# A change to a kernel

A Trainium2 kernel in Tile for eight cores. Each change is traced through the code before it is run; then its result is given, and at the end why.

## The inputs

From the reference program:

~~~python
kernel_name = 'mk_adaln_d2_jaxref_r8_3ee3b4'
~~~

The reference program's inputs, by name, type and shape, before any split over the cores:

~~~text
L0_attn_x: bfloat16 [1, 2048, 256]
L0_attn_Wq: bfloat16 [256, 256]
L0_attn_bq: bfloat16 [256]
L0_attn_Wk: bfloat16 [256, 256]
L0_attn_bk: bfloat16 [256]
L0_attn_Wv: bfloat16 [256, 256]
L0_attn_bv: bfloat16 [256]
L0_ffn_router_w: bfloat16 [8, 256]
L0_ffn_gate_w: bfloat16 [8, 256, 176]
L0_ffn_up_w: bfloat16 [8, 256, 176]
L0_ffn_down_w: bfloat16 [8, 176, 256]
L0_ffn_s_gate_w: bfloat16 [256, 352]
L0_ffn_s_gate_b: bfloat16 [352]
L0_ffn_s_up_w: bfloat16 [256, 352]
L0_ffn_s_up_b: bfloat16 [352]
L0_ffn_s_down_w: bfloat16 [352, 256]
L0_ffn_s_down_b: bfloat16 [256]
L0_c: bfloat16 [1, 256]
L0_wmod: bfloat16 [256, 1536]
L1_attn_A_l: bfloat16 [32, 32]
L1_attn_r_l: bfloat16 [1]
L1_attn_B_l: bfloat16 [32, 32]
L1_attn_C_l: bfloat16 [32, 32]
L1_ffn_weight: bfloat16 [256, 256]
L1_ffn_bias: bfloat16 [256]
L1_c: bfloat16 [1, 256]
L1_wmod: bfloat16 [256, 1536]
~~~

## The kernel

This version passes the check below. Parts that the changes do not touch are left out, as marked.

~~~python
import numpy as np
import concourse.bass as bass
import concourse.tile as tile
from concourse import mybir
F32 = mybir.dt.float32
BF = mybir.dt.bfloat16
ALU = mybir.AluOpType
ACT = mybir.ActivationFunctionType
AX = mybir.AxisListType
ET = mybir.EngineType
LIMIT = float((4 * 64) ** 2)
P = 128
CORES = [list(range(8))]
def input_shard_spec():
    return {"L0_attn_x": (None, ("core_a", "core_b", "hbm"), None)}
class K:
    def __init__(self, tc, ins, outs):
        self.tc, self.nc, self.ins, self.out = tc, tc.nc, ins, outs[0]
    def early_loads(self):
        nc, ins, w = self.nc, self.ins, self.w
        warm = w.tile([P, 1], F32, name="warm")
        nc.vector.memset(warm[:], 0.0)
        self.xt = w.tile([P, 2, 256], BF, name="xt")
        nc.sync.dma_start(out=self.xt[:], in_=ins["L0_attn_x"][0].rearrange("(s p) f -> p s f", p=P))
        self.wmod = [w.tile([P, 2, 1536], BF, name=f"wmod{l}") for l in range(2)]
        self.wm = [ins[f"L{l}_wmod"].rearrange("(k p) f -> p k f", p=P) for l in range(2)]
        self.c = [w.tile([P, 2], BF, name=f"c{l}") for l in range(2)]
# ... lines 28 to 30 left out
        def wload(name, key):
            t = w.tile([P, 2, 256], BF, name=name)
            nc.sync.dma_start(out=t[:], in_=ins[key].rearrange("(k p) f -> p k f", p=P))
            return t
        def col(key):
            t = w.tile([P, 2], BF, name=key + "_c")
            nc.sync.dma_start(out=t[:], in_=ins[key].rearrange("(k p) -> p k", p=P))
            return t
# ... lines 39 to 42 left out
        self.mhalf = w.tile([P, 2], F32, name="mhalf")
        nc.gpsimd.memset(self.mhalf[:], -0.5)
        self.ones = w.tile([P, P], BF, name="ones")
        nc.gpsimd.memset(self.ones[:], 1.0)
        self.idb = w.tile([P, P], BF, name="idb")
        nc.gpsimd.affine_select(out=self.idb[:], in_=self.ones[:], pattern=[[1, P]], compare_op=ALU.is_equal, fill=0.0, base=0, channel_multiplier=-1)
        junk = self.op.tile([P, 512], F32, tag="O", name="junk")
        for _ in range(34):
            nc.tensor.matmul(out=junk[:, 0:128], lhsT=self.ones[:], rhs=self.ones[:], start=True, stop=True)
        d = w.tile([P, 2, 4], BF, name="m4d")
        nc.gpsimd.affine_select(out=d[:], in_=self.ones[:, 0:8].rearrange("p (a i) -> p a i", a=2), pattern=[[-64, 2], [-16, 4]], compare_op=ALU.is_ge, fill=0.0, base=0, channel_multiplier=1)
        e = w.tile([P, 2, 4], BF, name="m4e")
        nc.gpsimd.affine_select(out=e[:], in_=d[:], pattern=[[64, 2], [16, 4]], compare_op=ALU.is_ge, fill=0.0, base=15, channel_multiplier=-1)
        m4 = w.tile([P, 4], BF, name="m4s")
        nc.gpsimd.tensor_tensor(out=m4[:], in0=e[:, 0, :], in1=e[:, 1, :], op=ALU.add)
        self.m4 = w.tile([P, 4, P], BF, name="m4")
        nc.vector.tensor_copy(out=self.m4[:], in_=m4[:].unsqueeze(2).to_broadcast([P, 4, P]))
        self.vk = w.tile([P, 2, 273], BF, name="vk")
        nc.gpsimd.memset(self.vk[:], 1.0)
        self.vmine = self.vk[:, :, 0:272].rearrange("p t (h d) -> p t h d", h=16)
        hd = w.tile([P, 8], BF, name="hd0")
        nc.gpsimd.affine_select(out=hd[:], in_=self.ones[:, 0:8], pattern=[[-16, 8]], compare_op=ALU.is_ge, fill=0.0, base=0, channel_multiplier=1)
        self.heads = w.tile([P, 8], BF, name="heads")
        nc.gpsimd.affine_select(out=self.heads[:], in_=hd[:], pattern=[[16, 8]], compare_op=ALU.is_ge, fill=0.0, base=15, channel_multiplier=-1)
        self.bkb, self.bqb = bk, bq
    def mid_loads(self):
        nc, ins, w = self.nc, self.ins, self.w
        nc.sync.dma_start(out=self.wmod[0][:, :, 512:1536], in_=self.wm[0][:, :, 512:1536])
        self.bv_r = self.row("L0_attn_bv")
        nc.sync.dma_start(out=self.c[1][:], in_=ins["L1_c"][0].rearrange("(k p) -> p k", p=P))
        self.rw = w.tile([8, 256], BF, name="rw")
        nc.sync.dma_start(out=self.rw[:], in_=ins["L0_ffn_router_w"][:, :])
    def row(self, key, n=256):
        t = self.w.tile([P, n], BF, name=key + "_r")
        self.nc.sync.dma_start(out=t[:], in_=self.ins[key].rearrange("(o f) -> o f", o=1).to_broadcast([P, n]))
        return t
    def late_loads(self):
        nc, ins, w = self.nc, self.ins, self.w
# ... lines 81 to 83 left out
        self.abc = w.tile([32, 3, 32], BF, name="abc")
# ... lines 85 to 87 left out
        self.fw = w.tile([P, 2, 256], BF, name="fw")
# ... lines 89 to 95 left out
        self.sel = w.tile([8, 11, P], BF, name="sel")
# ... lines 97 to 100 left out
        self.flag = w.tile([P, 1], F32, name="flag")
        nc.sync.dma_start(out=self.flag[:], in_=fld[bass.ds(self.pid, 1), :].rearrange("o p -> p o"))
        nc.sync.dma_start(out=self.gw[:, :, 1408:1760], in_=ins["L0_ffn_s_gate_w"].rearrange("(k p) i -> p k i", p=P))
        nc.sync.dma_start(out=self.uw[:, :, 1408:1760], in_=ins["L0_ffn_s_up_w"].rearrange("(k p) i -> p k i", p=P))
        nc.sync.dma_start(out=self.sb[0:1, 0, 0:352], in_=ins["L0_ffn_s_gate_b"].rearrange("(o f) -> o f", o=1))
        nc.sync.dma_start(out=self.sb[0:1, 1, 0:352], in_=ins["L0_ffn_s_up_b"].rearrange("(o f) -> o f", o=1))
        gw = ins["L0_ffn_gate_w"].rearrange("e (k p) i -> p k e i", p=P)
        uw = ins["L0_ffn_up_w"].rearrange("e (k p) i -> p k e i", p=P)
        for k in range(2):
            nc.sync.dma_start(out=self.gw[:, k, 0:1408].rearrange("p (e i) -> p e i", e=8), in_=gw[:, k])
            nc.sync.dma_start(out=self.uw[:, k, 0:1408].rearrange("p (e i) -> p e i", e=8), in_=uw[:, k])
    def dw_load(self):
        nc, ins = self.nc, self.ins
        nc.sync.dma_start(out=self.dw[:, 0:11, :], in_=ins["L0_ffn_down_w"].rearrange("e i f -> (e i) f").rearrange("(c p) f -> p c f", p=P))
        sd = ins["L0_ffn_s_down_w"]
        nc.sync.dma_start(out=self.dw[:, 11:13, :], in_=sd[0:256, :].rearrange("(c p) f -> p c f", p=P))
        nc.sync.dma_start(out=self.dw[0:96, 13, :], in_=sd[256:352, :])
    def pads(self):
        nc, w = self.nc, self.w
        self.gw = w.tile([P, 2, 1792], BF, name="gw")
        self.uw = w.tile([P, 2, 1792], BF, name="uw")
        self.dw = w.tile([P, 14, 256], BF, name="dw")
        self.sb = w.tile([P, 2, 384], BF, name="sbias")
        nc.gpsimd.memset(self.sb[:], 0.0)
        nc.gpsimd.memset(self.gw[:, :, 1760:1792], 0.0)
        nc.gpsimd.memset(self.uw[:, :, 1760:1792], 0.0)
        nc.gpsimd.memset(self.dw[96:128, 13, :], 0.0)
        self.idf = w.tile([P, P], F32, name="idf")
        nc.gpsimd.tensor_copy(out=self.idf[:], in_=self.idb[:])
        self.cb = [w.tile([P, 14, P], BF, name=f"cb{T}") for T in range(2)]
        for T in range(2):
            nc.gpsimd.memset(self.cb[T][:, 11:14, :], 0.5)
    def mod_prep(self, l):
        nc, w = self.nc, self.w
        c = self.c[l]
        th = w.tile([P, 2], F32, name=f"mt{l}")
        nc.scalar.activation(out=th[:], in_=c[:], func=ACT.Tanh, scale=0.5)
        nc.gpsimd.tensor_scalar(out=th[:], in0=th[:], scalar1=1.0, scalar2=0.5, op0=ALU.add, op1=ALU.mult)
        s = w.tile([P, 2], F32, name=f"ms{l}")
        nc.gpsimd.tensor_tensor(out=s[:], in0=th[:], in1=c[:], op=ALU.mult)
        hl = w.tile([P, 2, 2], BF, name=f"mhl{l}")
        nc.gpsimd.tensor_copy(out=hl[:, :, 0], in_=s[:])
        nc.gpsimd.tensor_tensor(out=hl[:, :, 1], in0=s[:], in1=hl[:, :, 0], op=ALU.subtract)
        return hl
    def mod_cols(self, l, hl, blocks, name):
        nc, w = self.nc, self.w
        n = len(blocks)
        ps = self.misc([P, n, 2, 2], F32)
        for i, b in enumerate(blocks):
            for f in range(2):
# ... lines 151 to 153 left out
        o = w.tile([P, n, 2], F32, name=name)
# ... lines 155 to 157 left out
    def mod_bcast(self, l, hl):
        nc, w = self.nc, self.w
        hb = w.tile([P, 2, 2, P], BF, name=f"mhb{l}")
        nc.gpsimd.tensor_copy(out=hb[:], in_=hl[:].unsqueeze(3).to_broadcast([P, 2, 2, P]))
        return hb
    def mod_row(self, l, hb, b, nm, lo=True):
        nc, w = self.nc, self.w
        ps = self.misc([P, 256], F32)
        o = w.tile([P, 256], F32, name=nm)
        self.rows[nm] = o
# ... lines 168 to 177 left out
    def clamp_gate(self, t, name):
        nc, w = self.nc, self.w
        s = w.tile(list(t.shape), F32, name=name + "_s")
        nc.vector.tensor_scalar(out=s[:], in0=t, scalar1=0.0, scalar2=2.0, op0=ALU.is_ge, op1=ALU.mult)
        m = w.tile(list(t.shape), F32, name=name + "_m")
        nc.vector.scalar_tensor_tensor(out=m[:], in0=t, scalar=-1.0, in1=t, op0=ALU.mult, op1=ALU.max)
        nc.vector.tensor_scalar(out=m[:], in0=m[:], scalar1=0.25, scalar2=None, op0=ALU.max)
        o = w.tile(list(t.shape), F32, name=name)
        nc.vector.scalar_tensor_tensor(out=o[:], in0=s[:], scalar=-1.0, in1=m[:], op0=ALU.add, op1=ALU.mult)
        return o
    def stats(self, tiles, tag):
        nc, s = self.nc, self.s
        n = len(tiles)
        st = s.tile([P, n, 6], F32, tag=tag + "st", name=tag + "st")
        mv = s.tile([P, n, 2], F32, tag=tag + "mv", name=tag + "mv")
        for i in range(n):
            nc.vector.bn_stats(out=st[:, i, :], in_=tiles[i])
            nc.vector.bn_aggr(out=mv[:, i, :], in_=st[:, i, :])
        return mv, self.rstd(mv, n, tag)
    def rstd(self, mv, n, tag):
        nc, s = self.nc, self.s
        rs = s.tile([P, n], F32, tag=tag + "rs", name=tag + "rs")
        ve = s.tile([P, n], F32, tag=tag + "ve", name=tag + "ve")
        nc.vector.tensor_scalar(out=ve[:], in0=mv[:, :, 1], scalar1=1e-5, scalar2=None, op0=ALU.add)
        nc.gpsimd.tensor_tensor(out=rs[:], in0=ve[:], in1=self.mhalf[:, 0:n], op=ALU.pow)
        return rs
    def norm(self, out, in_, mv, rs, i):
        self.nc.vector.tensor_scalar(out=out, in0=in_, scalar1=mv[:, i, 0:1], scalar2=rs[:, i:i + 1], op0=ALU.subtract, op1=ALU.mult)
    def misc(self, shape, dt):
        return self.mp.tile(shape, dt, tag="m", name="misc")
    def big(self, shape, dt):
        return self.gp.tile(shape, dt, tag="g", name="big") if self.tail else self.sp.tile(shape, dt, tag="S", name="big")
    def prep(self):
        nc, s, w = self.nc, self.s, self.w
        self.xn = w.tile([P, 2, 256], BF, name="xn")
# ... lines 213 to 215 left out
        self.bk = w.tile([P, 2], F32, name="bkf")
        nc.gpsimd.tensor_copy(out=self.bk[:], in_=self.bkb[:])
        self.bq = w.tile([P, 2], F32, name="bqf")
        nc.gpsimd.tensor_copy(out=self.bq[:], in_=self.bqb[:])
        pt = [self.big([P, 256], BF) for _ in range(2)]
        for i in range(2):
            self.norm(self.xn[:, i, :], self.xt[:, i, :], mv, rs, i)
            for c in range(2):
                nc.tensor.transpose(out=pt[c][:, i * P:(i + 1) * P], in_=self.xn[:, i, c * P:(c + 1) * P], identity=self.idb[:])
        hT = w.tile([P, 2, 256], BF, name="hT")
        nc.vector.tensor_scalar(out=hT[:, 0, :], in0=pt[0][:], scalar1=m0c[:, 1, 0:1], scalar2=m0c[:, 0, 0:1], op0=ALU.mult, op1=ALU.add)
        nc.scalar.activation(out=hT[:, 1, :], in_=pt[1][:], func=ACT.Identity, scale=m0c[:, 1, 1:2], bias=m0c[:, 0, 1:2])
        self.kmine = w.tile([P, 2, 2, P], BF, name="kmine")
        qt = w.tile([P, 2, 256], BF, name="qt")
        self.Q = [[w.tile([P, 4, P], BF, name=f"Q{T}{c}") for c in range(2)] for T in range(2)]
        def proj(ps, wt, fo):
            for k in range(2):
                nc.tensor.matmul(out=ps, lhsT=wt[:, k, fo * P:(fo + 1) * P], rhs=hT[:, k, :], start=(k == 0), stop=(k == 1))
        def expand(eng, T, c):
            eng.tensor_tensor(out=self.Q[T][c][:], in0=qt[:, c, T * P:(T + 1) * P].unsqueeze(1).to_broadcast([P, 4, P]),
                              in1=self.m4[:], op=ALU.mult)
        pk = [self.misc([P, 256], F32) for _ in range(2)]
        pq = [self.op.tile([P, 512], F32, tag="O", name="pq") for _ in range(2)]
        for fo in range(2):
# ... lines 240 to 245 left out
        def values():
            for t in range(2):
                pv = self.misc([P, 256], F32)
                for k in range(2):
                    nc.tensor.matmul(out=pv[:], lhsT=hT[:, k, t * P:(t + 1) * P], rhs=self.wv[:, k, :], start=(k == 0), stop=(k == 1))
                nc.vector.tensor_copy(out=self.vmine[:, t, :, 0:16], in_=pv[:].rearrange("p (h d) -> p h d", d=16))
        def norms(t, out):
            sq = s.tile([P, 2, 256], BF, tag="sq", name="sq")
            nc.vector.tensor_tensor(out=sq[:] if t is qt else sq[:].rearrange("p c (j t) -> p j c t", j=2), in0=t[:], in1=t[:], op=ALU.mult)
            yield
            ps = self.misc([8, 2, 256], F32)
            for c in range(2):
                nc.tensor.matmul(out=ps[:, c, :], lhsT=self.heads[:], rhs=sq[:, c, :], start=True, stop=True)
            nc.vector.tensor_reduce(out=out, in_=ps[:], axis=AX.X, op=ALU.max)
        def rest():
# ... lines 261 to 271 left out
            self.qm = w.tile([8, 2], F32, name="qmax")
# ... lines 273 to 279 left out
    def exchange(self):
        nc, w, tc = self.nc, self.w, self.tc
        self.ek = w.tile([P, 8, 512], BF, name="ek")
        self.ev = w.tile([P, 8, 546], BF, name="ev")
        self.every = w.tile([32, 8, 256], BF, name="every")
        self.evo = [w.tile([P, 8, 256], BF, name=f"evo{T}") for T in range(2)]
        self.ccx = tc.collective(replica_groups=CORES, shared_outs=[self.ek[:], self.ev[:], self.every[:], self.evo[0][:], self.evo[1][:]], sems=5)
        cc = self.cc = self.ccx.__enter__()
        self.bcast(0, self.ek, self.kmine[:].rearrange("p j c t -> p (j c t)"))
        self.values()
    def own_slot(self):
        nc = self.nc
        nc.sync.dma_start(out=self.ek[:, bass.ds(self.pid, 1), :], in_=self.ek[:, 7:8, :])
        nc.sync.dma_start(out=self.ev[:, bass.ds(self.pid, 1), :], in_=self.ev[:, 7:8, :])
    def kv(self, slot, j):
        if slot < 0:
            return (lambda c: self.kmine[:, j, c, :]), (lambda h: self.vmine[:, j, h, :])
        kk = self.ek[:, slot, :].rearrange("p (j c t) -> p j c t", j=2, c=2)
        vv = self.ev[:, slot, :].rearrange("p (j d) -> p j d", j=2)[:, :, 0:272].rearrange("p j (h d) -> p j h d", h=16)
        return (lambda c: kk[:, j, c, :]), (lambda h: vv[:, j, h, :])
    def scores(self, st):
        nc, T, c = self.nc, st["T"], st["c"]
        kf, st["vf"] = self.kv(st["slot"], st["j"])
        S = st["S"] = self.sp.tile([P, 8, P], F32, tag="S", name="S")
        for n in (2, 4) if self.idle else (4,):
            for i in range(2):
                rows = slice(64 * i, 64 * i + 64)
                nc.tensor.matmul(out=S[:, 4 * i:4 * i + n, :], lhsT=kf(c)[rows], rhs=self.Q[T][c][rows, 0:n, :], start=True, stop=True, skip_group_check=True)
    def exp(self, st):
        pe = st["pe"] = self.s.tile([P, 8, P], BF, tag="pexp", name="pexp", bufs=4)
        self.nc.scalar.activation(out=pe[:], in_=st["S"][:], func=ACT.Exp, scale=0.25)
    def av(self, st):
        nc, T, c = self.nc, st["T"], st["c"]
        if st["first"]:
            self.O[T] = self.op.tile([P, 512], F32, tag="O", name="O")
        O = self.O[T][:, 0:272].rearrange("p (h d) -> p h d", h=16)
        for i in range(8):
            nc.tensor.matmul(out=O[:, 8 * c + i, :], lhsT=st["pe"][:, i, :], rhs=st["vf"](8 * c + i),
                             start=(st["first"] and i == 0), stop=st["last"], skip_group_check=True)
        if st["last"]:
            if T == 1:
# ... lines 321 to 325 left out
    def pump(self):
        self.cols = 0
        for g in list(self.bg):
            if g[1] > 1:
                g[1] -= 1
                continue
            try:
                g[1] = next(g[0]) or 1
            except StopIteration:
                self.bg.remove(g)
        self.idle = self.cols < 200
    def attention(self, steps):
# ... lines 338 to 340 left out
        for i in range(n):
# ... lines 342 to 358 left out
            if nxt:
                self.exp(nxt)
        self.spin(2, False)
        self.av(steps[-1])
    def bound(self):
        nc, s, w = self.nc, self.s, self.w
        km = s.tile([8, 2], F32, tag="km", name="km")
# ... lines 366 to 368 left out
        kx = s.tile([8, 1], F32, tag="kx", name="kx")
        nc.vector.tensor_reduce(out=kx[:], in_=km[:], axis=AX.X, op=ALU.max)
        yield 2
        px = self.misc([1, 8], F32)
        nc.tensor.transpose(out=px[:], in_=kx[:], identity=self.idf[0:8, 0:8])
        mx = s.tile([1, 1], F32, tag="kmx", name="kmx")
        nc.vector.tensor_reduce(out=mx[:], in_=px[:], axis=AX.X, op=ALU.max)
        flag = w.tile([1, 1], mybir.dt.int32, name="unsafe")
# ... lines 377 to 379 left out
    def guard(self, pending):
        nc, s, w, tc = self.nc, self.s, self.w, self.tc
        rv, self.unsafe = self.unsafe, None
        with tc.If(rv > 0):
            nc.vector.tensor_copy(out=self.ek[:, 7, :], in_=self.kmine[:].rearrange("p j c t -> p (j c t)"))
            nc.vector.tensor_copy(out=self.ev[:, 7, :], in_=self.vk[:].rearrange("p j d -> p (j d)"))
            mx = w.tile([P, 2, 2, 2, 4, P], BF, name="gmx")
            acc = s.tile([P, 2, 272], F32, tag="hid", name="gacc")
# ... lines 388 to 392 left out
            def fetch(n):
                kc = s.tile([P, 2, P], BF, tag="uc2", name="gkc")
                nc.gpsimd.tensor_copy(out=kc[:], in_=ek[:, bass.ds(n, 1), :].rearrange("p o (c t) -> p (o c) t", c=2))
                return kc
            def scores(kc, T, c, g):
                S = self.misc([P, 4, P], F32)
                rows = slice(64 * g, 64 * g + 64)
                nc.tensor.matmul(out=S[:], lhsT=kc[rows, c, :], rhs=self.Q[T][c][rows, :, :], start=True, stop=True)
                return S
            with tc.For_i(0, 16) as n:
                kc = fetch(n)
                for T, c, g in combos:
                    S = scores(kc, T, c, g)
                    nc.vector.tensor_tensor(out=mx[:, T, c, g], in0=S[:], in1=mx[:, T, c, g], op=ALU.max)
            for T, c, g in combos:
                row = s.tile([1, 4, P], BF, tag="sg4", name="grow")
                nc.gpsimd.tensor_reduce(out=row[:], in_=mx[:, T, c, g], axis=AX.C, op=ALU.max)
                pb = self.misc([P, 4, P], F32)
                nc.tensor.matmul(out=pb[:], lhsT=self.ones[0:1, :], rhs=row[:], start=True, stop=True)
                nc.vector.tensor_copy(out=mx[:, T, c, g], in_=pb[:])
            with tc.For_i(0, 16) as n:
                kc = fetch(n)
                vc = s.tile([P, 16, 17], BF, tag="gvc", name="gvc", bufs=1)
                nc.gpsimd.tensor_copy(out=vc[:].rearrange("p h d -> p (h d)"), in_=ev[:, bass.ds(n, 1), 0:272].rearrange("p o d -> p (o d)"))
                for T, c, g in combos:
                    S = scores(kc, T, c, g)
                    pf = s.tile([P, 4, P], F32, tag="th4", name="gpf")
                    nc.vector.tensor_tensor(out=pf[:], in0=S[:], in1=mx[:, T, c, g], op=ALU.subtract)
                    pe = s.tile([P, 4, P], BF, tag="sg4", name="gpe")
                    nc.scalar.activation(out=pe[:], in_=pf[:], func=ACT.Exp, scale=0.25)
                    po = self.misc([P, 4, 17], F32)
                    h = 8 * c + 4 * g
                    for i in range(4):
                        nc.tensor.matmul(out=po[:, i, :], lhsT=pe[:, i, :], rhs=vc[:, h + i, :], start=True, stop=True)
                    a = acc[:, T, 17 * h:17 * h + 68]
                    nc.vector.tensor_tensor(out=a, in0=a, in1=po[:].rearrange("p h d -> p (h d)"), op=ALU.add)
            for T in range(2):
                O = acc[:, T, :].rearrange("p (h d) -> p h d", h=16)
                rec = s.tile([P, 16], F32, tag="rec16", name="grec")
                nc.vector.reciprocal(out=rec[:], in_=O[:, :, 16])
                t = s.tile([P, 16, 16], F32, tag="att16", name="gatt")
# ... lines 434 to 446 left out
    def a(self):
        next(self.first, None)
    def finish_half(self, T, c):
        nc, s, w = self.nc, self.s, self.w
        O = self.O[T][:, 0:272].rearrange("p (h d) -> p h d", h=16)
        if c != 1:
            self.x1[T] = w.tile([P, 256], F32, name=f"x1_{T}")
            self.st1[T] = w.tile([P, 1 if c is None else 2, 6], F32, name=f"st1_{T}")
# ... lines 455 to 457 left out
        rec = s.tile([P, n], F32, tag=f"rec{n}", name="rec")
        nc.vector.reciprocal(out=rec[:], in_=O[:, hs, 16])
        t = s.tile([P, n, 16], F32, tag=f"att{n}", name="att")
# ... lines 461 to 465 left out
    def ffn(self, T, tail):
# ... lines 467 to 469 left out
        mv = s.tile([P, 1, 2], F32, tag="fmv", name="fmv")
        nc.vector.bn_aggr(out=mv[:, 0, :], in_=self.st1[T][:])
        rs = self.rstd(mv, 1, "f")
        if tail:
            self.a()
        xn = s.tile([P, 256], F32, tag="fxn", name="fxn")
        self.norm(xn[:], x1[:], mv, rs, 0)
        x1s = w.tile([P, 256], F32, name=f"x1s_{T}")
        if tail:
            self.spin(11, False)
        else:
            nc.gpsimd.tensor_tensor(out=x1s[:], in0=x1[:], in1=self.R3[:], op=ALU.add)
            yield 4
        pt = [self.misc([P, P], F32) for _ in range(2)]
        hf = s.tile([P, 2, P], F32, tag="hf", name="hf")
        hb = s.tile([P, 2, P], BF, tag="hb", name="hb")
        self.cols += 256
        for c in range(2):
            nc.tensor.transpose(out=pt[c][:], in_=xn[:, c * P:(c + 1) * P], identity=self.idf[:])
        for c in range(2):
            sc, bi = self.m0c2[:, 1, c:c + 1], self.m0c2[:, 0, c:c + 1]
            if tail and c == 1:
                nc.scalar.activation(out=hf[:, c, :], in_=pt[c][:], func=ACT.Identity, scale=sc, bias=bi)
            else:
                nc.vector.tensor_scalar(out=hf[:, c, :], in0=pt[c][:], scalar1=sc, scalar2=bi, op0=ALU.mult, op1=ALU.add)
            if tail:
                nc.vector.tensor_copy(out=hb[:, c, :], in_=hf[:, c, :])
        if tail:
            self.spin(3)
            self.a()
            nc.gpsimd.tensor_tensor(out=x1s[:], in0=x1[:], in1=self.R3[:], op=ALU.add)
        else:
            nc.vector.tensor_copy(out=hb[:], in_=hf[:])
            yield 2
        hid = s.tile([P, 14, P], BF, tag="hid", name="hid")
        cn = s.tile([P, 8], F32, tag="cn", name="cn")
        cb = self.cb[T]
        def logits():
            pl = self.misc([P, 8], F32)
            self.cols += 256
            for c in range(2):
                nc.tensor.matmul(out=pl[:], lhsT=hf[:, c, :], rhs=self.rT[:, c, :], start=(c == 0), stop=(c == 1))
            return pl
        def route(pl):
            lg = s.tile([P, 8], F32, tag="lg", name="lg")
            nc.vector.tensor_copy(out=lg[:], in_=pl[:])
            mx = s.tile([P, 8], F32, tag="mx", name="mx")
            nc.vector.max(out=mx[:], in_=lg[:])
            dl = s.tile([P, 8], F32, tag="dl", name="dl")
            nc.vector.tensor_scalar(out=dl[:], in0=lg[:], scalar1=mx[:, 0:1], scalar2=None, op0=ALU.subtract)
            return lg, mx, dl
        def route2(lg, mx, dl):
            el = s.tile([P, 8], F32, tag="el", name="el")
            nc.scalar.activation(out=el[:], in_=dl[:], func=ACT.Exp)
            ce = s.tile([P, 8], F32, tag="ce", name="ce")
            den = s.tile([P, 1], F32, tag="den", name="den")
            nc.vector.scalar_tensor_tensor(out=ce[:], in0=lg[:], scalar=mx[:, 1:2], in1=el[:], op0=ALU.is_ge, op1=ALU.mult, accum_out=den[:])
            rd = s.tile([P, 1], F32, tag="rd", name="rd")
            nc.vector.reciprocal(out=rd[:], in_=den[:])
            nc.vector.tensor_scalar(out=cn[:], in0=ce[:], scalar1=rd[:], scalar2=None, op0=ALU.mult)
        def route_t():
            pc = self.misc([8, P], F32)[:] if tail else self.op.tile([8, 512], F32, tag="O", name="pc")[:, 0:P]
            nc.tensor.transpose(out=pc, in_=cn[:], identity=self.idf[:])
            cT = s.tile([8, P], BF, tag="cT", name="cT")
            nc.vector.tensor_copy(out=cT[:], in_=pc)
            return cT
        def select(a, n, cT):
            pb = self.misc([P, n, P], F32) if tail else self.op.tile([P, 4, P], F32, tag="O", name="pb")[:, 0:n, :]
            for j in range(n):
                nc.tensor.matmul(out=pb[:, j, :], lhsT=self.sel[:, a + j, :], rhs=cT[:], start=True, stop=True)
            if tail:
                return pb
            nc.vector.tensor_copy(out=cb[:, a:a + n, :], in_=pb)
        def scale(a, n, pb):
            nc.scalar.copy(out=cb[:, a:a + n, :], in_=pb[:])
            nc.vector.tensor_tensor(out=hid[:, a:a + n, :], in0=hid[:, a:a + n, :], in1=cb[:, a:a + n, :], op=ALU.mult)
        def gate_up(ch, pg, pu, halves=(0, 1)):
            sh = ch >= 11
            self.cols += 256 * len(halves)
            for u in halves:
                wt, ps = ((self.gw, pg), (self.uw, pu))[u]
                for k in range(2):
                    nc.tensor.matmul(out=ps, lhsT=wt[:, k, ch * P:(ch + 1) * P], rhs=hb[:, k, :], start=(k == 0), stop=(k == 1 and not sh))
                if sh:
                    nc.tensor.matmul(out=ps, lhsT=self.sb[:, u, (ch - 11) * P:(ch - 10) * P], rhs=self.ones[:], start=False, stop=True)
        def act(a, n, pg, pu, between=None):
            m = 4 if tail else 2
            th = s.tile([P, n, P], F32, tag=f"th{m}", name="th")
            nc.scalar.activation(out=th[:], in_=pg, func=ACT.Tanh, scale=0.5)
            uc = s.tile([P, n, P], BF, tag=f"uc{m}", name="uc")
            if tail:
                nc.scalar.copy(out=uc[:], in_=pu)
            sg = s.tile([P, n, P], BF, tag=f"sg{m}", name="sg")
            nc.vector.scalar_tensor_tensor(out=sg[:], in0=th[:], scalar=1.0, in1=pg, op0=ALU.add, op1=ALU.mult)
            if between:
                between()
            if tail and a == 11:
                nc.vector.scalar_tensor_tensor(out=hid[:, a:a + n, :], in0=sg[:], scalar=0.5, in1=uc[:], op0=ALU.mult, op1=ALU.mult)
            elif tail:
                nc.vector.tensor_tensor(out=hid[:, a:a + n, :], in0=sg[:], in1=uc[:], op=ALU.mult)
            else:
                nc.vector.tensor_tensor(out=uc[:], in0=sg[:], in1=pu, op=ALU.mult)
                nc.gpsimd.tensor_tensor(out=hid[:, a:a + n, :], in0=uc[:], in1=cb[:, a:a + n, :], op=ALU.mult)
        def down(pd, ch, i):
            self.cols += 256
            nc.tensor.matmul(out=pd, lhsT=hid[:, ch, :], rhs=self.dw[:, ch, :], start=(i == 0), stop=(i == 13))
        pd = self.op.tile([P, 512], F32, tag="O", name="pd")[:, 0:256] if tail else None
        if tail:
            done, cts = 0, []
            def group(a, n):
                pg, pu = self.big([P, 4, P], F32), self.big([P, 4, P], F32)
                for u in range(2):
                    for j in range(n):
                        gate_up(a + j, pg[:, j, :], pu[:, j, :], (u,))
                return pg[:, 0:n, :], pu[:, 0:n, :]
            def down_group(a, n):
                nonlocal done
                for ch in range(a, a + n):
                    down(pd, ch, done)
                    done += 1
            pl = logits()
            g11 = group(11, 3)
            route2(*route(pl))
            g0 = group(0, 4)
            act(11, 3, *g11, between=lambda: cts.append(route_t()))
            (cT,) = cts
            pb = select(0, 4, cT)
            act(0, 4, *g0)
            scale(0, 4, pb)
            g4 = group(4, 4)
            down_group(11, 3)
            self.a()
            self.spin(1)
            pb = select(4, 4, cT)
            act(4, 4, *g4)
            scale(4, 4, pb)
            g8 = group(8, 3)
            self.a()
            down_group(0, 4)
            self.spin(2)
            pb = select(8, 3, cT)
            act(8, 3, *g8)
            self.a()
            scale(8, 3, pb)
            self.a()
            down_group(4, 4)
            down_group(8, 3)
            self.spin(1)
        else:
            tiles = {}
            def chunk(ch):
                a = ch - ch % 2
                if ch % 2 == 0:
                    tiles[a] = self.misc([P, 2, 2, P], F32)
                gate_up(ch, tiles[a][:, 0, ch % 2, :], tiles[a][:, 1, ch % 2, :])
            def pair(a):
                act(a, 2, tiles[a][:, 0], tiles[a][:, 1])
            chunk(12)
            yield 1
            rt = route(logits())
            yield 1
            chunk(13)
            yield 1
            route2(*rt)
            pair(12)
            chunk(0)
            yield 1
            chunk(1)
            cT = route_t()
            yield 1
            chunk(2)
            select(0, 4, cT)
            yield 1
            pair(0)
            chunk(3)
            yield 1
            chunk(4)
            select(4, 4, cT)
            yield 1
            pair(2)
            chunk(5)
            yield 1
            chunk(6)
            select(8, 3, cT)
            yield 1
            pair(4)
            chunk(7)
            yield 1
            chunk(8)
            yield 1
            pair(6)
            chunk(9)
            yield 1
            chunk(10)
            yield 1
            pair(8)
            chunk(11)
            yield 1
            pd = self.op.tile([P, 512], F32, tag="O", name="pd")[:, 0:256]
            order = [12, 13] + list(range(12))
            for i, ch in enumerate(order):
                down(pd, ch, i)
                if i == 1:
                    pair(10)
                if i == 5:
                    pc = self.misc([P, 2, 256], F32)
                    self.cols += 1024
                    for k in range(2):
                        for c in range(2):
                            nc.tensor.matmul(out=pc[:, k, :], lhsT=self.m1b[:, k, c, :], rhs=self.bw[:, c, :], start=(c == 0), stop=(c == 1))
                    self.R4s = w.tile([P, 256], F32, name="R4s")
                    self.C4 = w.tile([P, 256], F32, name="C4")
                    nc.vector.tensor_tensor(out=self.R4s[:], in0=pc[:, 0, :], in1=self.R4[:], op=ALU.add)
                    nc.vector.tensor_copy(out=self.C4[:], in_=pc[:, 1, :])
                if i % 3 == 1:
                    yield 1
            self.a_down = True
            while not self.tail:
                yield 1
        x2 = w.tile([P, 256], F32, name=f"x2_{T}")
        nc.vector.tensor_tensor(out=x2[:], in0=pd, in1=x1s[:], op=ALU.add)
        if T == 0:
            yield from self.mix_first(x2)
        else:
            self.mix_rest(x2)
    def mix_first(self, x2):
        nc, s, w = self.nc, self.s, self.w
        mv, rs = self.stats([x2[:]], "f")
        yield 1
        xn = s.tile([P, 256], BF, tag="fxm", name="fxm")
        self.norm(xn[:], x2[:], mv, rs, 0)
        hm = s.tile([P, 256], F32, tag="hm", name="hm")
        nc.gpsimd.tensor_tensor(out=hm[:], in0=xn[:], in1=self.cap1[:], op=ALU.mult)
        h3 = w.tile([P, 256], BF, name="h3")
        nc.gpsimd.tensor_tensor(out=h3[:], in0=hm[:], in1=self.sa1[:], op=ALU.add)
        self.bcast(2, self.every, h3[0:32, :])
        yield 1
        b3 = w.tile([P, 256], F32, name="b3_0")
        xg = s.tile([P, 256], F32, tag="fxg", name="fxg")
        nc.gpsimd.tensor_tensor(out=b3[:], in0=x2[:], in1=self.G2[:], op=ALU.add)
        nc.gpsimd.tensor_tensor(out=xg[:], in0=xn[:], in1=self.G1[:], op=ALU.mult)
        nc.gpsimd.tensor_tensor(out=b3[:], in0=b3[:], in1=xg[:], op=ALU.add)
        mh = w.tile([P, 2, P], BF, name="mh")
        pm = self.misc([P, 2, P], F32)
        for c in range(2):
            nc.tensor.matmul(out=pm[:, c, :], lhsT=h3[:, c * P:(c + 1) * P], rhs=self.MT[:], start=True, stop=True)
        nc.scalar.copy(out=mh[:], in_=pm[:])
        uw = s.tile([32, 2, 256], BF, tag="uw32", name="uw32")
        pu = self.misc([32, 2, 256], F32)
        for i in range(2):
            nc.tensor.matmul(out=pu[:, i, :], lhsT=self.abcT[:, 1 + i, :], rhs=self.every[:, 0, :], start=True, stop=True)
        nc.vector.tensor_copy(out=uw[:], in_=pu[:])
        yield 1
        att = w.tile([P, 2, 256], BF, name="att1")
        attr = self.attr = w.tile([P, 2, 256], BF, name="attr")
        rel = s.tile([P, 2, 256], BF, tag="gvc", name="rel", bufs=1)
        ps = self.misc([P, 2, 256], F32)
        for c in range(2):
            nc.tensor.matmul(out=ps[:, c, :], lhsT=uw[:, 0, c * P:(c + 1) * P], rhs=uw[:, 1, :], start=True, stop=True)
        nc.scalar.activation(out=rel[:], in_=ps[:], func=ACT.Relu)
        for c in range(2):
            nc.vector.scalar_tensor_tensor(out=attr[:, c, :], in0=ps[:, c, :], scalar=0.0, in1=self.rga[c][:], op0=ALU.max, op1=ALU.mult)
        for c in range(2):
            nc.gpsimd.tensor_tensor(out=att[:, c, :], in0=rel[:, c, :], in1=(self.ga1, self.ga1z)[c][:], op=ALU.mult)
        yield 1
        pc = self.misc([P, 2, 256], F32)
        for i in range(2):
            for c in range(2):
                nc.tensor.matmul(out=pc[:, i, :], lhsT=self.m1b[:, 2 + i, c, :], rhs=attr[:, c, :], start=(c == 0), stop=(c == 1))
        ag = s.tile([P, 2, 256], F32, tag="th4", name="ag")
        nc.scalar.copy(out=ag[:], in_=pc[:])
        nc.gpsimd.tensor_tensor(out=self.GC[:], in0=ag[:, 1, :], in1=self.G1[:], op=ALU.add)
        nc.gpsimd.tensor_tensor(out=self.G2r[:], in0=ag[:, 0, :], in1=self.G2[:], op=ALU.add)
        yield 1
        pa = self.misc([P, 256], F32)
        for c in range(2):
            nc.tensor.matmul(out=pa[:], lhsT=mh[:, c, :], rhs=att[:, c, :], start=(c == 0), stop=(c == 1))
        x3 = w.tile([P, 256], F32, name="x3_0")
        nc.vector.tensor_tensor(out=x3[:], in0=pa[:], in1=b3[:], op=ALU.add)
        mv, rs = self.stats([x3[:]], "f")
        yield 1
        nm = s.tile([P, 1], F32, tag="nm", name="nm")
        nc.vector.scalar_tensor_tensor(out=nm[:], in0=mv[:, 0, 0:1], scalar=-1.0, in1=rs[:], op0=ALU.mult, op1=ALU.mult)
        xn = s.tile([P, 256], BF, tag="fxb", name="fxb")
        nc.scalar.activation(out=xn[:], in_=x3[:], func=ACT.Identity, scale=rs[:, 0:1], bias=nm[:, 0:1])
        x3s = w.tile([P, 256], F32, name="x3s_0")
        nc.gpsimd.tensor_tensor(out=x3s[:], in0=x3[:], in1=self.R4[:], op=ALU.add)
        yield 1
        pt = self.big([P, 2, P], BF)
        hb = s.tile([P, 2, P], BF, tag="hb", name="hb4")
        for c in range(2):
            nc.tensor.transpose(out=pt[:, c, :], in_=xn[:, c * P:(c + 1) * P], identity=self.idb[:])
        for c in range(2):
            nc.scalar.activation(out=hb[:, c, :], in_=pt[:, c, :], func=ACT.Identity, scale=self.m1c[:, 1, c:c + 1], bias=self.m1c[:, 0, c:c + 1])
        yield 1
        po = self.big([P, 256], F32)
        for c in range(2):
            nc.tensor.matmul(out=po[:], lhsT=hb[:, c, :], rhs=self.bw[:, c, :], start=(c == 0), stop=(c == 1))
        fin = w.tile([P, 256], BF, name="fin0")
        nc.vector.tensor_tensor(out=fin[:], in0=po[:], in1=x3s[:], op=ALU.add)
        self.gather(0, fin)
    def scaled_t(self, x, b, tag):
        nc = self.nc
        pt = [self.misc([P, P], F32) for _ in range(2)]
        o = self.s.tile([P, 2, P], BF, tag=tag, name=tag)
        for c in range(2):
            nc.tensor.transpose(out=pt[c][:], in_=x[:, c * P:(c + 1) * P], identity=self.idf[:])
        nc.scalar.mul(out=o[:, 1, :], in_=pt[1][:], mul=self.m1c[:, b, 1:2])
        nc.vector.tensor_scalar(out=o[:, 0, :], in0=pt[0][:], scalar1=self.m1c[:, b, 0:1], scalar2=None, op0=ALU.mult)
        return o
    def mix_rest(self, x2):
        nc, s, w = self.nc, self.s, self.w
        st = s.tile([P, 6], F32, tag="fst", name="fst")
        mv = s.tile([P, 1, 2], F32, tag="fmv", name="fmv")
        nc.vector.bn_stats(out=st[:], in_=x2[:])
        D = s.tile([P, 256], F32, tag="fxg", name="fxg")
        nc.gpsimd.tensor_tensor(out=D[:], in0=x2[:], in1=self.G1[:], op=ALU.mult)
        mh = self.scaled_t(x2, 5, "hb")
        nc.vector.bn_aggr(out=mv[:, 0, :], in_=st[:])
        rs = self.rstd(mv, 1, "f")
        b3 = w.tile([P, 256], F32, name="b3_1")
        nc.gpsimd.tensor_tensor(out=b3[:], in0=x2[:], in1=self.G2r[:], op=ALU.add)
        pa = self.misc([P, 256], F32)
        for c in range(2):
            nc.tensor.matmul(out=pa[:], lhsT=mh[:, c, :], rhs=self.attr[:, c, :], start=(c == 0), stop=(c == 1))
        self.spin(2)
        self.a()
        nc.vector.scalar_tensor_tensor(out=D[:], in0=self.GC[:], scalar=mv[:, 0, 0:1], in1=D[:], op0=ALU.mult, op1=ALU.subtract)
        self.a()
        nc.vector.tensor_tensor(out=D[:], in0=pa[:], in1=D[:], op=ALU.subtract)
        x3 = w.tile([P, 256], F32, name="x3_1")
        nc.vector.scalar_tensor_tensor(out=x3[:], in0=D[:], scalar=rs[:, 0:1], in1=b3[:], op0=ALU.mult, op1=ALU.add)
        self.last(1, x3)
    def last(self, T, x3):
        nc, s, w = self.nc, self.s, self.w
        st = s.tile([P, 6], F32, tag="fst", name="fst")
        mv = s.tile([P, 1, 2], F32, tag="fmv", name="fmv")
        nc.vector.bn_stats(out=st[:], in_=x3[:])
        hb = self.scaled_t(x3, 1, "hb")
        nc.vector.bn_aggr(out=mv[:, 0, :], in_=st[:])
        rs = self.rstd(mv, 1, "f")
        x3s = w.tile([P, 256], F32, name=f"x3s_{T}")
        nc.gpsimd.tensor_tensor(out=x3s[:], in0=x3[:], in1=self.R4s[:], op=ALU.add)
        po = self.misc([P, 256], F32)
        for c in range(2):
            nc.tensor.matmul(out=po[:], lhsT=hb[:, c, :], rhs=self.bw[:, c, :], start=(c == 0), stop=(c == 1))
        E = s.tile([P, 256], F32, tag="fxg", name="E4")
        nc.vector.tensor_scalar(out=E[:], in0=self.C4[:], scalar1=mv[:, 0, 0:1], scalar2=None, op0=ALU.mult)
        self.a()
        nc.vector.tensor_tensor(out=E[:], in0=po[:], in1=E[:], op=ALU.subtract)
        fin = w.tile([P, 256], BF, name=f"fin{T}")
        nc.vector.scalar_tensor_tensor(out=fin[:], in0=E[:], scalar=rs[:, 0:1], in1=x3s[:], op0=ALU.mult, op1=ALU.add)
        self.gather(T, fin)
    def spin(self, n, late=True):
        if late and self.junk is None:
            self.junk = self.op.tile([P, 512], F32, tag="O", name="junk2")
        junk = self.junk if late else self.big([P, 512], F32)
        for _ in range(n):
            self.nc.tensor.matmul(out=junk[:], lhsT=self.ones[:], rhs=self.gw[:, 0, 0:512], start=True, stop=True)
    def bcast(self, i, every, src):
        sem = self.cc.sems[i]
        self.cc.remote_dma_broadcast_einops(every[:], src, remote_sem=sem, repeat="R p f -> S p R f")
        self.cc.wait_inc(sem, 16, acquire=[every[:]])
    def gather(self, T, fin):
        self.bcast(3 + T, self.evo[T], fin[:])
        o = self.out[0].rearrange("(r t p) f -> t p r f", t=2, p=P)
        self.nc.sync.dma_start(out=o[T], in_=self.evo[T][:])
    def late_prep(self, hl0):
        nc, w, s = self.nc, self.w, self.s
        self.rows = {}
        hb = self.mod_bcast(0, hl0)
        hl = self.mod_prep(1)
        hb1 = self.mod_bcast(1, hl)
        self.pads()
        yield 1
        yield from self.mod_row(0, hb, 2, "ga0r")
        self.ga0 = self.clamp_gate(self.rows["ga0r"][:], "ga0")
        yield from self.mod_row(0, hb, 0, "sa0", False)
        yield from self.mod_row(0, hb, 1, "ca0", False)
        sa, ca = self.rows["sa0"], self.rows["ca0"]
        R1 = w.tile([P, 256], F32, name="R1")
        R2 = w.tile([P, 256], F32, name="R2")
        nc.vector.scalar_tensor_tensor(out=R1[:], in0=ca[:], scalar=1.0, in1=self.ga0[:], op0=ALU.add, op1=ALU.mult)
        nc.vector.tensor_tensor(out=R2[:], in0=sa[:], in1=self.bv_r[:], op=ALU.add)
        nc.vector.tensor_tensor(out=R2[:], in0=R2[:], in1=self.ga0[:], op=ALU.mult)
        self.base = [w.tile([P, 256], F32, name=f"base{T}") for T in range(2)]
        for T in range(2):
            b = self.base[T]
            nc.gpsimd.tensor_tensor(out=b[:], in0=self.xn[:, T, :], in1=R1[:], op=ALU.mult)
            nc.gpsimd.tensor_tensor(out=b[:], in0=b[:], in1=R2[:], op=ALU.add)
            nc.gpsimd.tensor_tensor(out=b[:], in0=b[:], in1=self.xt[:, T, :], op=ALU.add)
        yield from self.mod_row(0, hb, 5, "gb0r")
        self.gb0 = self.clamp_gate(self.rows["gb0r"][:], "gb0")
        self.m0c2 = self.mod_cols(0, hl0, [3, 4], "m0c2")
        yield 1
        pr = self.misc([P, 2, 8], BF)
        for c in range(2):
            nc.tensor.transpose(out=pr[:, c, :], in_=self.rw[:, c * P:(c + 1) * P], identity=self.idb[0:8, 0:8])
        self.rT = w.tile([P, 2, 8], F32, name="rT")
        nc.vector.tensor_copy(out=self.rT[:], in_=pr[:])
        yield 2
        c3 = self.mod_cols(1, hl, [3, 4, 5], "m1c3")
        yield 1
        c0 = self.mod_cols(1, hl, [0, 1], "m1c0")
        self.m1c = w.tile([P, 6, 2], F32, name="m1c")
# ... lines 875 to 877 left out
        self.m1b = w.tile([P, 4, 2, P], BF, name="m1b")
        nc.gpsimd.tensor_copy(out=self.m1b[:, 0:2], in_=self.m1c[:, 0:2, :].unsqueeze(3).to_broadcast([P, 2, 2, P]))
        nc.gpsimd.tensor_copy(out=self.m1b[:, 2:4], in_=self.m1c[:, 4:6, :].unsqueeze(3).to_broadcast([P, 2, 2, P]))
        yield 2
        self.clean = True
        yield 2
        self.clean = False
        yield from self.mod_row(1, hb1, 0, "sa1", False)
        self.sa1 = self.rows["sa1"]
        yield from self.mod_row(1, hb1, 1, "ca1", False)
        self.cap1 = w.tile([P, 256], F32, name="cap1")
        nc.vector.tensor_scalar(out=self.cap1[:], in0=self.rows["ca1"][:], scalar1=1.0, scalar2=None, op0=ALU.add)
        yield 1
        yield from self.mod_row(1, hb1, 2, "ga1r")
        self.ga1 = self.clamp_gate(self.rows["ga1r"][:], "ga1")
        yield 1
        self.G1 = w.tile([P, 256], F32, name="G1")
        self.G2 = w.tile([P, 256], F32, name="G2")
        nc.gpsimd.tensor_tensor(out=self.G1[:], in0=self.cap1[:], in1=self.ga1[:], op=ALU.mult)
        nc.gpsimd.tensor_tensor(out=self.G2[:], in0=self.sa1[:], in1=self.ga1[:], op=ALU.mult)
        self.ga1z = w.tile([P, 256], F32, name="ga1z")
        nc.gpsimd.affine_select(out=self.ga1z[:], in_=self.ga1[:], pattern=[[1, 256]], compare_op=ALU.not_equal, fill=0.0, base=-(127 * 256 + 255), channel_multiplier=256)
# ... lines 900 to 902 left out
        self.R4 = w.tile([P, 256], F32, name="R4")
        nc.gpsimd.tensor_tensor(out=self.R4[:], in0=self.fb_r[:], in1=gb1[:], op=ALU.mult)
        ab = w.tile([P, 2], F32, name="absum")
        nc.vector.tensor_reduce(out=ab[:], in_=self.fw[:], axis=AX.X, op=ALU.add, apply_absolute_value=True)
        al = w.tile([P, 2], F32, name="alpha")
        nc.vector.scalar_tensor_tensor(out=al[:], in0=ab[:], scalar=1.0 / 256.0, in1=gbc[:], op0=ALU.mult, op1=ALU.mult)
        sg = w.tile([P, 2, 256], BF, name="sgnw")
# ... lines 910 to 912 left out
        self.rf = w.tile([P, 1], F32, name="rf")
        nc.gpsimd.tensor_copy(out=self.rf[:], in_=self.r_r[:])
        self.abcT = w.tile([32, 3, 32], BF, name="abcT")
        nc.vector.transpose(out=self.abcT[:], in_=self.abc[:])
        yield 3
        pt = self.misc([P, 2, 2, P], BF)
        for k in range(2):
            for c in range(2):
                nc.tensor.transpose(out=pt[:, c, k, :], in_=sg[:, k, c * P:(c + 1) * P], identity=self.idb[:])
        self.bw = w.tile([P, 2, 256], BF, name="bwT")
        nc.vector.tensor_copy(out=self.bw[:].rearrange("p c (k o) -> p c k o", k=2), in_=pt[:])
        self.rga = [w.tile([P, 256], F32, name=f"rga{c}") for c in range(2)]
        nc.gpsimd.tensor_scalar(out=self.rga[0][:], in0=self.ga1[:], scalar1=self.rf[:, 0:1], scalar2=None, op0=ALU.mult)
        nc.gpsimd.tensor_scalar(out=self.rga[1][:], in0=self.ga1z[:], scalar1=self.rf[:, 0:1], scalar2=None, op0=ALU.mult)
        self.G2r = w.tile([P, 256], F32, name="G2r")
        self.GC = w.tile([P, 256], F32, name="GC")
        mt = w.tile([P, P], BF, name="MTA")
        nf = w.tile([P, 1], F32, name="nflag")
        nc.vector.tensor_scalar(out=nf[:], in0=self.flag[:], scalar1=-1.0, scalar2=1.0, op0=ALU.mult, op1=ALU.add)
        nc.vector.tensor_scalar(out=mt[:], in0=self.idf[:], scalar1=self.rf[:, 0:1], scalar2=nf[:, 0:1], op0=ALU.mult, op1=ALU.mult)
        nc.vector.scalar_tensor_tensor(out=mt[0:32, 0:32], in0=self.abcT[:, 0, :], scalar=self.flag[0:32, 0:1], in1=mt[0:32, 0:32], op0=ALU.mult, op1=ALU.add)
        self.MT = mt
    def down_prep(self):
        nc, w = self.nc, self.w
        self.R3 = w.tile([P, 256], F32, name="R3")
        nc.gpsimd.tensor_tensor(out=self.R3[:], in0=self.sdb_r[:], in1=self.gb0[:], op=ALU.mult)
        for ch in range(14):
            nc.vector.tensor_tensor(out=self.dw[:, ch, :], in0=self.dw[:, ch, :], in1=self.gb0[:], op=ALU.mult)
            yield 1
    def run(self):
        tc, nc = self.tc, self.nc
        with tc.sbuf_pool(name="w", bufs=1) as self.w, tc.sbuf_pool(name="s", bufs=2) as self.s, \
# ... lines 945 to 960 left out
            def start_a():
                self.bg.append([self.ffn(0, False), 1])
            steps = []
            own = [(-1, j) for j in range(2)]
            rem = [(s, j) for s in range(7) for j in range(2)]
            for T, ks, first, last, done in ((1, own, True, False, None), (0, own, True, False, None), (0, rem, False, True, start_a), (1, rem, False, True, None)):
                for i, (slot, j) in enumerate(ks):
                    for c in range(2):
                        steps.append(dict(T=T, slot=slot, j=j, c=c, first=(first and i == 0 and c == 0), last=(last and i == len(ks) - 1), done=done))
            self.late, self.late_at = late, 5
            self.a_down = False
            self.idle, self.cols, self.unsafe, self.clean = True, 0, None, False
            self.tail, self.junk = False, None
            self.attention(steps)
            (self.first,) = [g[0] for g in self.bg]
            while not self.a_down:
                next(self.first)
            self.tail = True
            sp.__exit__(None, None, None)
            with tc.psum_pool(name="gp", bufs=4, reuse_waits="tile") as self.gp:
                for _ in self.ffn(1, True):
                    pass
                for _ in self.first:
                    pass
            self.ccx.__exit__(None, None, None)
def kernel(tc, ins, outs):
    K(tc, ins, outs).run()
~~~

## The check

Each version is built for the chip and then run in the instruction-level simulator with its race detector on. The run must end, and the outputs must be finite and agree with the reference within bounds. A version can fail by a data race, a semaphore race, a deadlock, NaN or inf, wrong values, a read of memory that it has not written, or a refusal by the build. The simulator fills memory that was never written with NaN and refuses most reads of bytes that still belong to an earlier tile. Tile gives a tile its slot at its first write; tiles of one tag take their slots in the order in which the code first writes them, while other ready work may be reordered; a deadlock over slots is found when the kernel is built.

## Change 1, to the kernel above

~~~diff
--- before.py
+++ after.py
@@ -595,21 +595,20 @@
             (cT,) = cts
             pb = select(0, 4, cT)
             act(0, 4, *g0)
+            self.a()
             scale(0, 4, pb)
             g4 = group(4, 4)
             down_group(11, 3)
             self.a()
-            self.spin(1)
             pb = select(4, 4, cT)
             act(4, 4, *g4)
             scale(4, 4, pb)
             g8 = group(8, 3)
+            self.spin(1)
+            down_group(0, 4)
             self.a()
-            down_group(0, 4)
-            self.spin(2)
             pb = select(8, 3, cT)
             act(8, 3, *g8)
-            self.a()
             scale(8, 3, pb)
             self.a()
             down_group(4, 4)
@@ -699,9 +698,9 @@
         xn = s.tile([P, 256], BF, tag="fxm", name="fxm")
         self.norm(xn[:], x2[:], mv, rs, 0)
         hm = s.tile([P, 256], F32, tag="hm", name="hm")
-        nc.gpsimd.tensor_tensor(out=hm[:], in0=xn[:], in1=self.cap1[:], op=ALU.mult)
+        nc.vector.tensor_tensor(out=hm[:], in0=xn[:], in1=self.cap1[:], op=ALU.mult)
         h3 = w.tile([P, 256], BF, name="h3")
-        nc.gpsimd.tensor_tensor(out=h3[:], in0=hm[:], in1=self.sa1[:], op=ALU.add)
+        nc.vector.tensor_tensor(out=h3[:], in0=hm[:], in1=self.sa1[:], op=ALU.add)
         self.bcast(2, self.every, h3[0:32, :])
         yield 1
         b3 = w.tile([P, 256], F32, name="b3_0")
@@ -709,16 +708,11 @@
         nc.gpsimd.tensor_tensor(out=b3[:], in0=x2[:], in1=self.G2[:], op=ALU.add)
         nc.gpsimd.tensor_tensor(out=xg[:], in0=xn[:], in1=self.G1[:], op=ALU.mult)
         nc.gpsimd.tensor_tensor(out=b3[:], in0=b3[:], in1=xg[:], op=ALU.add)
-        mh = w.tile([P, 2, P], BF, name="mh")
-        pm = self.misc([P, 2, P], F32)
-        for c in range(2):
-            nc.tensor.matmul(out=pm[:, c, :], lhsT=h3[:, c * P:(c + 1) * P], rhs=self.MT[:], start=True, stop=True)
-        nc.scalar.copy(out=mh[:], in_=pm[:])
         uw = s.tile([32, 2, 256], BF, tag="uw32", name="uw32")
         pu = self.misc([32, 2, 256], F32)
         for i in range(2):
             nc.tensor.matmul(out=pu[:, i, :], lhsT=self.abcT[:, 1 + i, :], rhs=self.every[:, 0, :], start=True, stop=True)
-        nc.vector.tensor_copy(out=uw[:], in_=pu[:])
+        nc.scalar.copy(out=uw[:], in_=pu[:])
         yield 1
         att = w.tile([P, 2, 256], BF, name="att1")
         attr = self.attr = w.tile([P, 2, 256], BF, name="attr")
@@ -732,6 +726,11 @@
         for c in range(2):
             nc.gpsimd.tensor_tensor(out=att[:, c, :], in0=rel[:, c, :], in1=(self.ga1, self.ga1z)[c][:], op=ALU.mult)
         yield 1
+        mh = w.tile([P, 2, P], BF, name="mh")
+        pm = self.misc([P, 2, P], F32)
+        for c in range(2):
+            nc.tensor.matmul(out=pm[:, c, :], lhsT=h3[:, c * P:(c + 1) * P], rhs=self.MT[:], start=True, stop=True)
+        nc.scalar.copy(out=mh[:], in_=pm[:])
         pc = self.misc([P, 2, 256], F32)
         for i in range(2):
             for c in range(2):
@@ -741,7 +740,7 @@
         nc.gpsimd.tensor_tensor(out=self.GC[:], in0=ag[:, 1, :], in1=self.G1[:], op=ALU.add)
         nc.gpsimd.tensor_tensor(out=self.G2r[:], in0=ag[:, 0, :], in1=self.G2[:], op=ALU.add)
         yield 1
-        pa = self.misc([P, 256], F32)
+        pa = self.big([P, 256], F32)
         for c in range(2):
             nc.tensor.matmul(out=pa[:], lhsT=mh[:, c, :], rhs=att[:, c, :], start=(c == 0), stop=(c == 1))
         x3 = w.tile([P, 256], F32, name="x3_0")
~~~

### Trace

1. The diff, in order.
- Tail of `ffn`: a new `self.a()` between `act(0, 4, *g0)` and `scale(0, 4, pb)`. The `self.spin(1)` before `select(4, 4, cT)` goes. After `g8`, `self.spin(1)`, `down_group(0, 4)`, `self.a()` replace a, down, `spin(2)`. The a between `act(8, ...)` and `scale(8, ...)` goes. Tags m, g, O.
- `mix_first`: `hm` and `h3` move to VectorE.
- `mh`/`pm` move two stages later (tag m).
- The copy `pu`→`uw` moves to ScalarE.
- `pa` moves from `misc` (m) to `big` (g).

2. Does the number of resumes still match the generator? Stages of `mix_first` end at: stats; bcast; uw; att; GC/G2r; x3 stats; x3s; hb4; end.
Before: after `rstd`, after `spin(3)`, after `down_group(11, 3)`, after `g8`, after `act(8)`, after `scale(8)`, two in `mix_rest`, one in `last`: 9.
After: `rstd`, `spin(3)`, after `act(0)`, after `down_group(11, 3)`, after `down_group(0, 4)`, after `scale(8)`, then 2 and 1: 9.
The sixth resume is at the same place in both, so `attr` (4), `G2r` and `GC` (5) exist before `mix_rest` reads `self.attr`, `self.G2r`, `self.GC`.

3. `hm` and `h3` on VectorE: do operands fit? `xn` is bf16 and `cap1`, `sa1` are fp32, all SBUF, all starting at partition 0, [P, 256]. Both SBUF inputs start in one quadrant, so the hang that the Trainium skill describes for inputs in different quadrants has no first instruction here. `h3` is complete on 128 partitions before `self.bcast(2, self.every, h3[0:32, :])`, and the tile dependency on `h3` orders the send after the VectorE write.

4. `uw` through `nc.scalar.copy(out=uw[:], in_=pu[:])`: `pu` is [32, 2, 256] fp32, 2048 bytes per partition, one bank, both halves written by matmuls. ScalarE may read PSUM, and the bf16 output lies in SBUF. Readers of `uw` are the stage 4 matmuls, later in code.

5. Stage 3 now sits earlier: can PE wait for ever on `self.every`? The `pu` matmul needs `wait_inc(sem, 16, acquire=[every[:]])`, met once all cores send `h3`. Each send depends on stage 1 and 2 work: `x2`, stats, norm, `hm`, `h3`. None of it depends on `g4`, `select(4)` or the `pu` matmul. Every core runs the same order, so each sender reaches its send without needing a receive. PE only stalls.

6. Tag m with stage 3 between `select(0)` and `scale(0)`: order is `pl`, `pc` of `route_t`, `pb`, `pu`, then `scale` reads `pb`. Live at once: `pb` and `pu`, two. `mp` bufs is in the omitted part of `run`, but `pt = [self.misc(...) for _ in range(2)]` already holds two. `pl` and `pc` end in copies before, so `pu` needs no slot held by something later.
Stage 4: `ps` alone, with `pb` of group 0 already consumed by `scale(0)`. Stage 5: group 4's `pb` is consumed; `pm` is copied, then `pc` copied: at most two. Then `select(8)`.

7. Tag g, four slots: `g11`+`g0` fill four, freed by `act(11)` and `act(0)`; `g4` and `g8` take two each. Does `pa` meet four live tiles? It is first written in resume 6, after `act(8)`, the last reader of `g8`; nothing of g is live then. `self.tail` is true and `gp` open, so `big` uses `gp`. Later `pt` and `po` follow in resumes 8 and 9, each read in or before its next stage. No held slot precedes its own releaser.

8. `mh` later: `pm` reads `h3` (w pool, named once) and `self.MT`, set by `late_prep`. Its reader is `pa` in resume 6, after resume 5. Two `start=True` matmuls write separate columns of `pm` and nothing accumulates across them; the same holds for `pu`. In `pc` each i closes before the next begins.

9. Tag th4, two slots in s: now th(4), `ag`, th(8). `ag` is read by two GpSimd adds within its stage, and th(4) by its `sg` before; th(8) therefore finds a slot whose readers all precede it.

10. Spins: `spin(3)` already made `self.junk`; the remaining spin writes it with nobody reading. `down_group` order is 11–13, 0–3, 4–7, 8–10: `done` ends at 14, start on 0, stop on 13. `down_group(0, 4)` follows `scale(0)`.

11. Weighing: no cycle, unwritten read or value change was found. The riskiest new access is the early `pu` matmul reading `every[:, 0, :]` with `pb` still live; the send's independence from later PE work and the count of two m tiles close it. The forecast is a pass, with the unseen pool sizes as remaining doubt.

Verdict before the run: it passes the check (chance of passing: 90 in 100).

### Result

The version passed the check.

## Why change 1 passed

A near version deadlocked:

~~~text
concourse.bass_interp.DeadlockException: Deadlock detected!
Tile misc_2086 (needed by I-2087, InstMatmult from kernel.py::718) is waiting for a slot of tag 'm' of pool 'mp' (bufs=2); all of that tag's slots are held by misc_2064, misc_2082.
If the tiles on a line above must be live at the same time, raise bufs= for their tag or give some of them another tag.
Core 0, ins I-2088, InstMatmult from kernel.py::718 deadlocked waiting for instruction I-2087, InstMatmult from kernel.py::718 to start in instruction I-2088
Core 0, ins I-2089, InstTensorCopy from kernel.py::719 deadlocked waiting for instruction I-2088, InstMatmult from kernel.py::718 to complete in instruction I-2089
[cut]
~~~

From that version to this one:

~~~diff
--- before.py
+++ after.py
@@ -709,8 +709,4 @@
         nc.gpsimd.tensor_tensor(out=xg[:], in0=xn[:], in1=self.G1[:], op=ALU.mult)
         nc.gpsimd.tensor_tensor(out=b3[:], in0=b3[:], in1=xg[:], op=ALU.add)
-        mh = w.tile([P, 2, P], BF, name="mh")
-        pm = self.misc([P, 2, P], F32)
-        for c in range(2):
-            nc.tensor.matmul(out=pm[:, c, :], lhsT=h3[:, c * P:(c + 1) * P], rhs=self.MT[:], start=True, stop=True)
         uw = s.tile([32, 2, 256], BF, tag="uw32", name="uw32")
         pu = self.misc([32, 2, 256], F32)
@@ -718,5 +714,4 @@
             nc.tensor.matmul(out=pu[:, i, :], lhsT=self.abcT[:, 1 + i, :], rhs=self.every[:, 0, :], start=True, stop=True)
         nc.scalar.copy(out=uw[:], in_=pu[:])
-        nc.scalar.copy(out=mh[:], in_=pm[:])
         yield 1
         att = w.tile([P, 2, 256], BF, name="att1")
@@ -732,4 +727,9 @@
             nc.gpsimd.tensor_tensor(out=att[:, c, :], in0=rel[:, c, :], in1=(self.ga1, self.ga1z)[c][:], op=ALU.mult)
         yield 1
+        mh = w.tile([P, 2, P], BF, name="mh")
+        pm = self.misc([P, 2, P], F32)
+        for c in range(2):
+            nc.tensor.matmul(out=pm[:, c, :], lhsT=h3[:, c * P:(c + 1) * P], rhs=self.MT[:], start=True, stop=True)
+        nc.scalar.copy(out=mh[:], in_=pm[:])
         pc = self.misc([P, 2, 256], F32)
         for i in range(2):
~~~

The tightest place is stage 3 of `mix_first`, now resumed by the `self.a()` between `act(0, 4, *g0)` and `scale(0, 4, pb)`. There `pb` from `select(0, 4, cT)` still holds one slot of tag 'm', because its reader `scale` comes later in the code. The message gives the rule: pool 'mp' has bufs=2. So this stage may hold only one further 'm' tile at a time.

The passing version opens only `pu` there, and `nc.scalar.copy(out=uw[:], in_=pu[:])` empties it: `pb` and `pu` make two.

The near version also opened `pm` before `pu` and placed `nc.scalar.copy(out=mh[:], in_=pm[:])` after the copy of `pu`. Tiles and instructions share one numbering, and counting back through the printed code from misc_2086 makes the held tiles misc_2064 and misc_2082 `pb` and `pm`; misc_2086 is `pu`, whose first matmul I-2087 never starts. I-2088 waits on I-2087 and the copy I-2089 on I-2088, while the copy of `pm` and `scale` come after them in the code.

Now `pm` sits in stage 5, resumed after `scale(4, 4, pb)` and before `select(8, 3, cT)`. No `pb` is live, so `pm` and `pc` fit. The kernel before the change resumed stage 3 only after `scale(0, 4, pb)` and copied `pm` before the `pu` matmuls.

On a chip. No chip run of this version is shown, and a pass in the simulator leaves that open.

The trace in hindsight. The forecast was right, and step 6 decided it: `pb` and `pu` are two live 'm' tiles, and stages 4 and 5 meet no live `pb`. Its size for 'mp' was inferred, since the pool line is left out; the two-tile `pt` list supported at least two, and the near version's message confirms bufs=2.

One count is false. Step 10 says "the remaining spin writes it"; after `spin(3)` three late spins remain: `self.spin(1)` after `g8`, `self.spin(1)` after `down_group(8, 3)`, and `self.spin(2)` in `mix_rest`. The conclusion stands, as no printed line reads `self.junk`. In step 5, "without needing a receive" holds only for `every`: `x2` rests on keys and values received earlier, and the argument needs no more than that no send of `h3` waits for a receive of `every`.

The nine resumes of step 2 recount correctly in both versions. The pass settles the doubt over pool sizes in step 11.

To carry over. When a generator's resume point moves between a PSUM tile's write and its reader, count that tile with every tile of the same tag the resumed stage opens, and check that each is read before the next one needs its slot.
